# A change to a kernel

A Trainium2 kernel in raw Bass for eight cores. Each change is traced through the code before it is run; then its result is given, and at the end why.

## The inputs

From the reference program:

~~~python
kernel_name = 'mk_seq_postln_d1_jaxref_1024_cbb286'
def setup_inputs(seed: int = 0):
    np.random.seed(seed)
    _w = jnp.asarray
    def _L0_attn_setup():
        import jax, jax.numpy as jnp
        import numpy as np
        D_IN, W_POS = (1024, 128)
        POS2_, POS3_, SCR4_ = (144, 272, 403)
        B, S = (4, 4096)
        def _make_params():
            w_q = np.zeros((W_POS + 1, D_IN), dtype=np.float32)
            b_q = -np.ones(W_POS + 1, dtype=np.float32)
            for k in range(W_POS):
                w_q[k, POS3_ + k] = 2.0
            b_q[W_POS] = 1.0
            w_k = np.zeros((W_POS + 1, D_IN), dtype=np.float32)
            b_k = -np.ones(W_POS + 1, dtype=np.float32)
            for k in range(W_POS):
                w_k[k, POS2_ + k] = 2.0
            b_k[W_POS] = 0.0
            w_v = np.zeros((D_IN, D_IN), dtype=np.float32)
            b_v = np.zeros(D_IN, dtype=np.float32)
            b_v[SCR4_] = 1.0
            k_0 = np.zeros(W_POS + 1, dtype=np.float32)
            k_0[W_POS] = float(W_POS - 1)
            v_0 = np.zeros(D_IN, dtype=np.float32)
            return {k: jnp.asarray(v) for k, v in dict(w_q=w_q, b_q=b_q, w_k=w_k, b_k=b_k, w_v=w_v, b_v=b_v, k_0=k_0, v_0=v_0).items()}
        key = jax.random.key(seed)
        inp = {'x': jax.random.normal(key, (B, S, D_IN), dtype=jnp.float32)}
        inp.update(_make_params())
        return inp
    _L0_attn_in = _L0_attn_setup()
    def _L0_ffn_setup():
        import jax, jax.numpy as jnp
        import numpy as np
        ALPHA = 1.0
        key = jax.random.key(seed)
        ks = jax.random.split(key, 7)
        B, S, IN, OUT = (8, 8192, 1024, 1024)
        RANK, DDIM, UDIM = (4, 100, 50)
        return {'hidden_states': jax.random.normal(ks[0], (B, S, IN), dtype=jnp.float32), 'W': jax.random.normal(ks[1], (OUT, IN), dtype=jnp.float32) * 0.02, 'b': jax.random.normal(ks[2], (OUT,), dtype=jnp.float32) * 0.02, 'lora_down': jax.random.normal(ks[3], (RANK, DDIM), dtype=jnp.float32) * 0.1, 'lora_up': jax.random.normal(ks[4], (UDIM, RANK), dtype=jnp.float32) * 0.1, 'down_aux': jax.random.normal(ks[5], (DDIM, IN), dtype=jnp.float32) * 0.03, 'up_aux': jax.random.normal(ks[6], (OUT, UDIM), dtype=jnp.float32) * 0.03}
    _L0_ffn_in = _L0_ffn_setup()
    _d = {
        "L0_attn_x": _L0_attn_in["x"],
        "L0_attn_w_q": _L0_attn_in["w_q"],
        "L0_attn_b_q": _L0_attn_in["b_q"],
        "L0_attn_w_k": _L0_attn_in["w_k"],
        "L0_attn_b_k": _L0_attn_in["b_k"],
        "L0_attn_w_v": _L0_attn_in["w_v"],
        "L0_attn_b_v": _L0_attn_in["b_v"],
        "L0_attn_k_0": _L0_attn_in["k_0"],
        "L0_attn_v_0": _L0_attn_in["v_0"],
        "L0_ffn_W": _L0_ffn_in["W"],
        "L0_ffn_b": _L0_ffn_in["b"],
        "L0_ffn_lora_down": _L0_ffn_in["lora_down"],
        "L0_ffn_lora_up": _L0_ffn_in["lora_up"],
        "L0_ffn_down_aux": _L0_ffn_in["down_aux"],
        "L0_ffn_up_aux": _L0_ffn_in["up_aux"],
    }
    _x0 = _d["L0_attn_x"]
    _d["L0_attn_x"] = jax.random.normal(jax.random.fold_in(jax.random.key(seed), 1), (8, 2048, 1024), dtype=_x0.dtype)
    del _x0
    return _d
~~~

## The kernel

This version passes the check below. Lines that stand in the diff are not repeated here, as marked.

~~~python
import numpy as np
import ml_dtypes
import concourse.bass as bass
import concourse.mybir as mybir
from concourse.bass_utils import run_bass_kernel_spmd
F32 = mybir.dt.float32
BF16 = mybir.dt.bfloat16
AX = mybir.AxisListType.X
OP = mybir.AluOpType
AF = mybir.ActivationFunctionType
S = 2048
D = 1024
NT = 16
ND = 8
# ... lines 15 to 31 stand in the diff
    v0b_d = nc.dram_tensor("v0b", [128, D], F32, kind="ExternalInput")
    bb_d = nc.dram_tensor("bb", [128, D], F32, kind="ExternalInput")
    WT_d = nc.dram_tensor("WT", [D, D], F32, kind="ExternalInput")
    da_d = nc.dram_tensor("da", [100, D], F32, kind="ExternalInput")
    uaT_d = nc.dram_tensor("uaT", [50, D], F32, kind="ExternalInput")
    ldT_d = nc.dram_tensor("ldT", [100, 4], F32, kind="ExternalInput")
# ... lines 38 to 46 stand in the diff
    def region(nbytes):
        off = top[0]
        top[0] += (nbytes + 31) // 32 * 32
        return off
    XT = at("XT", ND * S, BF16, region(ND * S * 2))
# ... lines 52 to 59 stand in the diff
    QT = at("QT", S, BF16, region(S * 2))
    KT = at("KT", S, BF16, region(S * 2))
    QR = at("QR", S, BF16, region(S * 2))
    KE = at("KE", 512, BF16, region(1024))
    P = [at(f"p{i}", S, BF16, region(S * 2)) for i in range(2)]
    o_we = region(ND * D * 2)
    WEFF = at("WEFF", ND * D, BF16, o_we)
    WQS = at("WQS", ND * WQ, F32, o_we)
    X1B = [at(f"x1b{i}", D, BF16, region(D * 2)) for i in range(2)]
    o_x1t = region(4 * D * 2)
    X1T = [at(f"x1t{i}", D, BF16, o_x1t + i * D * 2) for i in range(4)]
    DAB = at("DAB", D, BF16, o_x1t)
    UAB = at("UAB", D, BF16, o_x1t + D * 2)
    BVB = at("BVB", D, F32, region(D * 4))
    V0B = at("V0B", D, F32, region(D * 4))
    BB = at("BB", D, F32, region(D * 4))
    VT = at("VT", D, F32, region(D * 4))
    AB = at("AB", D, BF16, region(D * 2))
    UB = at("UB", D, BF16, region(D * 2))
    LDB = at("LDB", 4, BF16, region(32))
    LUB = at("LUB", 4, BF16, region(32))
    SEL = at("SEL", 512, BF16, region(1024))
    WZ = at("WZ", 512, BF16, region(1024))
    K0M = at("K0M", 1, BF16, region(32))
    K0E = at("K0E", 1, BF16, region(32))
    BCOL = at("BCOL", 3, F32, region(32))
    EPSC = at("EPSC", 1, F32, region(32))
    M2 = at("M2", 32, F32, region(128))
    NM = at("NM", 16, F32, region(64))
    PS = at("PS", 16, F32, region(64))
# ... lines 90 to 95 stand in the diff
    LN1 = at("LN1", 16, F32, region(64))
    R1 = at("R1", 16, F32, region(64))
    NM1 = at("NM1", 16, F32, region(64))
    MV2 = at("MV2", 32, F32, region(128))
    MN2 = at("MN2", 16, F32, region(64))
    LN2 = at("LN2", 16, F32, region(64))
    R2 = at("R2", 16, F32, region(64))
    NM2 = at("NM2", 16, F32, region(64))
    assert top[0] <= nc.sbuf_usable_end, top[0]
    PB = nc.alloc_psum_tensor("PB", [128, 4096], F32)
# ... lines 106 to 115 stand in the diff
    q_pt = [sem(f"q_pt{i}") for i in range(2)]
    q_x1t = [sem(f"q_x1t{i}") for i in range(2)]
    q_x = [sem(f"q_x{i}") for i in range(NT)]
    q_out = [sem(f"q_out{i}") for i in range(NS)]
# ... lines 120 to 166 stand in the diff
                if j >= 4:
                    sy.wait_ge(t_pv, 2 * (j - 4) + 2)
                sy.dma_start_transpose(PT[j % 4][:, :].rearrange("p (c q) -> p c q", c=NT),
                                       P[j % 2][:, :]).then_inc(q_pt[j % 2], 16)
            def store(k):
                if k < NT - 1:
                    sy.wait_ge(a_out, k + 1)
                    sy.dma_start(out_d[k * 128:(k + 1) * 128, :],
                                 RING[k % NS][:, :]).then_inc(q_out[k % NS], 16)
                else:
                    for n in range(2):
                        sy.wait_ge(a_out, k + 1 + n)
                        sy.dma_start(out_d[k * 128:(k + 1) * 128, n * 512:(n + 1) * 512],
                                     RING[k % NS][:, n * 512:(n + 1) * 512]
                                     ).then_inc(q_out[k % NS], 16)
            p_transpose(0)
            p_transpose(1)
            for i in range(NT):
                if i >= 3:
                    store(i - 3)
                if 4 <= i < 12:
                    sy.wait_ge(q_out[i - 4], 16)
                    sy.dma_start(RING[i - 4][:, :],
                                 x_d[(i + 4) * 128:(i + 5) * 128, :]).then_inc(q_x[i + 4], 16)
                if i + 2 < NT:
                    p_transpose(i + 2)
                sy.wait_ge(a_x1b, i + 1)
                if i >= 4:
                    sy.wait_ge(t_ffn, 2 * (i - 4) + 2)
                sy.dma_start_transpose(X1T[i % 4][:, :].rearrange("p (c q) -> p c q", c=ND),
                                       X1B[i % 2][:, :]).then_inc(q_x1t[i % 2], 16)
            for k in range(NT - 3, NT):
                store(k)
            for r in range(NS):
                sy.wait_ge(q_out[r], 48 if r == NS - 1 else 32)
        @blk.tensor
        def _(te):
# ... lines 204 to 234 stand in the diff
                    ik = te.matmul(bank(bk), WQK[:, c * WQ + 128:c * WQ + 256], rhs,
                                   start=(c == 0), stop=(c == ND - 1))
                iq.then_inc(t_qk, 1)
                ik.then_inc(t_qk, 1)
            def vmm(u, c):
                t, n = VU[u]
                return te.matmul(bank(VBANK[u]),
# ... lines 242 to 264 stand in the diff
                    ins = vmm(u, c)
                ins.then_inc(t_v, 1)
            def e2():
                te.wait_ge(a_qk, 6)
                for c in range(ND):
                    for n in range(4):
                        ins = te.matmul(PB[32 * n:32 * n + 32, 0:512],
                                        WQK[:, c * WQ + 256:c * WQ + 288],
                                        XT[:, c * S + n * 512:c * S + (n + 1) * 512],
                                        start=(c == 0), stop=(c == ND - 1),
                                        tile_position=(0, 32 * n))
                ins.then_inc(t_e2, 1)
            def spread_q():
                te.wait_ge(a_e2, 1)
                te.wait_ge(q_sel, 16)
                for n in range(4):
                    ins = te.matmul(bank(n), SEL[:, n * 128:(n + 1) * 128], KE[:, :],
                                    start=True, stop=True)
                ins.then_inc(t_qr, 1)
            def sinks():
                te.wait_ge(a_lora, 1)
                te.wait_ge(q_k0, 32)
                for j in range(NT):
                    te.matmul(PB[:, j:j + 1], QT[:, j * 128:(j + 1) * 128],
                              K0M[:, :], start=True, stop=False)
                    ins = te.matmul(PB[:, j:j + 1], QR[0:2, j * 128:(j + 1) * 128],
                                    K0E[0:2, :], start=False, stop=True)
                ins.then_inc(t_sink, 1)
            def lora():
                te.wait_ge(a_qr, 1)
                te.wait_ge(q_lora, 64)
                for n in range(2):
                    te.matmul(PB[0:4, n * 512:(n + 1) * 512], LDB[0:100, :],
                              DAB[0:100, n * 512:(n + 1) * 512], start=True, stop=True)
                for n in range(2):
                    ins = te.matmul(PB[0:4, (2 + n) * 512:(3 + n) * 512], LUB[0:50, :],
                                    UAB[0:50, n * 512:(n + 1) * 512], start=True, stop=True)
                ins.then_inc(t_lora, 1)
            def scores(j):
                if j == 0:
                    te.wait_ge(v_sink, 1)
                else:
                    te.wait_ge(a_exp, j)
                for n in range(4):
                    te.matmul(bank(n), QT[:, j * 128:(j + 1) * 128],
                              KT[:, n * 512:(n + 1) * 512], start=True, stop=False)
                for n in range(4):
                    ins = te.matmul(bank(n), QR[32 * n:32 * n + 2, j * 128:(j + 1) * 128],
                                    KE[32 * n:32 * n + 2, :], start=False, stop=True,
                                    tile_position=(32 * n, 0))
                ins.then_inc(t_s, 1)
            def ct(c):
                if c == 0:
                    te.wait_ge(a_lora, 1)
                    te.wait_ge(v_v, 24)
                else:
                    te.wait_ge(v_weff, c)
                for n in range(2):
                    ins = te.matmul(bank(6 + n), AB[0:4, c * 128:(c + 1) * 128],
                                    UB[0:4, n * 512:(n + 1) * 512], start=True, stop=True)
                ins.then_inc(t_ct, 1)
            def pv(i, n):
                if n == 0:
                    te.wait_ge(q_pt[i % 2], 16 * (i // 2 + 1))
                te.wait_ge(v_y, 2 * (i - 1) + n + 1) if i >= 1 else te.wait_ge(v_v, 31 + n)
                for c in range(NT):
                    ins = te.matmul(bank(4 + n), PT[i % 4][:, c * 128:(c + 1) * 128],
                                    VH[:, c * D + n * 512:c * D + (n + 1) * 512],
                                    start=(c == 0), stop=(c == NT - 1))
                ins.then_inc(t_pv, 1)
            def ffn(i, n):
                if n == 0:
                    te.wait_ge(q_x1t[i % 2], 16 * (i // 2 + 1))
                if i == 0:
                    te.wait_ge(v_weff, ND)
                else:
                    te.wait_ge(v_z, 2 * (i - 1) + n + 1)
                for c in range(ND):
                    ins = te.matmul(bank(6 + n), X1T[i % 4][:, c * 128:(c + 1) * 128],
                                    WEFF[:, c * D + n * 512:c * D + (n + 1) * 512],
                                    start=(c == 0), stop=(c == ND - 1))
# ... lines 346 to 359 stand in the diff
            vunit(19)
            vunit(20)
            spread_q()
            vunit(21)
            vunit(22)
            lora()
            vunit(23)
            vunit(24)
            sinks()
            vunit(25)
            ct(0)
            scores(0)
            vunit(26)
            ct(1)
            vunit(27)
            vunit(28)
            scores(1)
            vunit(29)
            ct(2)
            vunit(30)
            ct(3)
            vunit(31)
            for i in range(NT):
                if i + 2 < NT:
                    scores(i + 2)
                pv(i, 0)
                if i < 2:
                    ct(4 + 2 * i)
                pv(i, 1)
                if i < 2:
                    ct(5 + 2 * i)
                else:
                    ffn(i - 2, 0)
                    ffn(i - 2, 1)
            for i in range(NT - 2, NT):
                ffn(i, 0)
                ffn(i, 1)
        @blk.vector
# ... lines 398 to 423 stand in the diff
                ve.drain()
                ve.tensor_reduce(NM[:, j:j + 1], M2[:, 2 * j:2 * j + 2], axis=AX, op=OP.max,
                                 negate=True).then_inc(v_nm, 1)
            def row_sum(j):
                ve.wait_ge(a_ps, j + 1)
# ... lines 429 to 435 stand in the diff
                if n == 0:
                    ve.wait_ge(g_xs, i + 1)
                ve.scalar_tensor_tensor(RING[i % NS][:, sl], bank(4 + n), RLH[:, i:i + 1],
                                        RING[i % NS][:, sl], OP.mult, OP.add).then_inc(v_y, 1)
                ve.drain()
                ve.bn_stats(ST[:, 6 * n:6 * n + 6], RING[i % NS][:, sl])
            def aggr1(i):
                ve.drain()
                ve.bn_aggr(MV1[:, 2 * i:2 * i + 2], ST[:, 0:12])
                ve.drain()
                ve.tensor_scalar_mul(MN1[:, i:i + 1], MV1[:, 2 * i:2 * i + 1],
                                     -1.0).then_inc(v_ag1, 1)
            def weff(c):
                ve.wait_ge(t_ct, c + 1)
                if c == 0:
                    ve.wait_ge(q_w, 128)
                ve.tensor_tensor(WEFF[:, c * D:(c + 1) * D], bank(6, 2),
                                 WEFF[:, c * D:(c + 1) * D], OP.add).then_inc(v_weff, 1)
            def z_half(i, n):
                sl = slice(n * 512, (n + 1) * 512)
                ve.wait_ge(t_ffn, 2 * i + n + 1)
                if n == 0:
                    ve.wait_ge(g_yb, i + 1)
                ve.tensor_tensor(RING[i % NS][:, sl], RING[i % NS][:, sl], bank(6 + n),
                                 OP.add).then_inc(v_z, 1)
                ve.drain()
                ve.bn_stats(ST[:, 12 + 6 * n:18 + 6 * n], RING[i % NS][:, sl])
            def aggr2(i):
                ve.drain()
                ve.bn_aggr(MV2[:, 2 * i:2 * i + 2], ST[:, 12:24])
                ve.drain()
# ... lines 467 to 484 stand in the diff
                           PB[:, 0:NT]).then_inc(v_sink, 1)
            vevac(25)
            weff(0)
            smax(0)
            vevac(26)
            weff(1)
            row_sum(0)
            vevac(27)
            vevac(28)
            smax(1)
            vevac(29)
            weff(2)
            vevac(30)
            weff(3)
            row_sum(1)
            vevac(31)
            for i in range(NT):
                if i + 2 < NT:
                    smax(i + 2)
                y_half(i, 0)
                if i < 2:
                    weff(4 + 2 * i)
                if i + 2 < NT:
                    row_sum(i + 2)
                y_half(i, 1)
                aggr1(i)
                if i < 2:
                    weff(5 + 2 * i)
                else:
                    z_half(i - 2, 0)
                    z_half(i - 2, 1)
                    aggr2(i - 2)
            for i in range(NT - 2, NT):
                z_half(i, 0)
                z_half(i, 1)
                aggr2(i)
# ... lines 521 to 541 stand in the diff
                    ac.wait_ge(q_bcol, 16)
                ac.wait_ge(t_qk, 2 * sc + 2)
                ac.activation(QT[:, sc * 512:(sc + 1) * 512], bank(bq), AF.Identity,
                              bias=BCOL[:, 0:1], scale=1.0).then_inc(a_qk, 1)
                ac.activation(KT[:, sc * 512:(sc + 1) * 512], bank(bk), AF.Identity,
                              bias=BCOL[:, 1:2], scale=1.0).then_inc(a_qk, 1)
            def pexp(j):
                ac.wait_ge(v_nm, j + 1)
                if j >= 2:
                    ac.wait_ge(q_pt[j % 2], 16 * (j // 2))
                ac.activation(P[j % 2][:, :], bank(0, 4), AF.Exp, bias=NM[:, j:j + 1], scale=1.0,
                              accum_out=LACC[:, j:j + 1]).then_inc(a_exp, 1)
                ac.activation(PS[:, j:j + 1], M2[:, 2 * j + 1:2 * j + 2], AF.Exp,
                              bias=NM[:, j:j + 1], scale=1.0).then_inc(a_ps, 1)
            def rstd1(i):
                ac.wait_ge(v_ag1, i + 1)
                ac.activation(LN1[:, i:i + 1], MV1[:, 2 * i + 1:2 * i + 2], AF.Ln,
                              bias=EPSC[:, :], scale=1.0).then_inc(a_ln1, 1)
                ac.wait_ge(a_ln1, i + 1)
                ac.activation(R1[:, i:i + 1], LN1[:, i:i + 1], AF.Exp,
                              scale=-0.5).then_inc(a_r1, 1)
                ac.wait_ge(a_r1, i + 1)
                ac.activation(NM1[:, i:i + 1], MN1[:, i:i + 1], AF.Copy,
                              scale=R1[:, i:i + 1]).then_inc(a_n1, 1)
            def x1b(i):
                ac.wait_ge(a_n1, i + 1)
                if i >= 2:
                    ac.wait_ge(q_x1t[i % 2], 16 * (i // 2))
                ac.activation(X1B[i % 2][:, :], RING[i % NS][:, :], AF.Identity,
                              bias=NM1[:, i:i + 1], scale=R1[:, i:i + 1]).then_inc(a_x1b, 1)
            def rstd2(i):
                ac.wait_ge(v_ag2, i + 1)
                ac.activation(LN2[:, i:i + 1], MV2[:, 2 * i + 1:2 * i + 2], AF.Ln,
                              bias=EPSC[:, :], scale=1.0).then_inc(a_ln2, 1)
                ac.wait_ge(a_ln2, i + 1)
                ac.activation(R2[:, i:i + 1], LN2[:, i:i + 1], AF.Exp,
                              scale=-0.5).then_inc(a_r2, 1)
                ac.wait_ge(a_r2, i + 1)
                ac.activation(NM2[:, i:i + 1], MN2[:, i:i + 1], AF.Copy,
                              scale=R2[:, i:i + 1]).then_inc(a_n2, 1)
            def norm2(i):
                ac.wait_ge(a_n2, i + 1)
                if i < NT - 1:
                    ac.activation(RING[i % NS][:, :], RING[i % NS][:, :], AF.Identity,
                                  bias=NM2[:, i:i + 1], scale=R2[:, i:i + 1]).then_inc(a_out, 1)
                else:
                    for n in range(2):
                        sl = slice(n * 512, (n + 1) * 512)
                        ac.activation(RING[i % NS][:, sl], RING[i % NS][:, sl], AF.Identity,
# ... lines 591 to 606 stand in the diff
            ac.wait_ge(t_qr, 1)
            ac.activation(QR[:, :], bank(0, 4), AF.Copy).then_inc(a_qr, 1)
            ac.wait_ge(t_lora, 1)
            ac.activation(AB[0:4, :], PB[0:4, 0:1024], AF.Copy)
            ac.activation(UB[0:4, :], PB[0:4, 1024:2048], AF.Copy).then_inc(a_lora, 1)
            pexp(0)
            pexp(1)
            ac.wait_ge(v_init, 2)
            for i in range(NT):
                if i >= 3:
                    rstd2(i - 3)
                    norm2(i - 3)
                if i + 2 < NT:
                    pexp(i + 2)
                rstd1(i)
                x1b(i)
            for i in range(NT - 3, NT):
                rstd2(i)
                norm2(i)
        @blk.gpsimd
# ... lines 627 to 635 stand in the diff
            g.dma_start(DAB[0:100, :], da_d[:, :]).then_inc(q_lora, 16)
            g.dma_start(UAB[0:50, :], uaT_d[:, :]).then_inc(q_lora, 16)
            g.dma_start(LDB[0:100, :], ldT_d[:, :]).then_inc(q_lora, 16)
            g.dma_start(LUB[0:50, :], lu_d[:, :]).then_inc(q_lora, 16)
            for i in range(NS):
                g.dma_start(RING[i][:, :], x_d[i * 128:(i + 1) * 128, :]).then_inc(q_x[i], 16)
            def add_sink(i):
                g.wait_ge(v_rl, i + 1)
# ... lines 644 to 651 stand in the diff
            def add_bias(i):
                g.wait_ge(a_x1b, i + 1)
                g.tensor_scalar(RING[i % NS][:, :], RING[i % NS][:, :], R1[:, i:i + 1],
                                NM1[:, i:i + 1], OP.mult, OP.add).then_inc(g_x1, 1)
                g.wait_ge(g_x1, i + 1)
# ... lines 657 to 662 stand in the diff
                if i >= 1:
                    add_bias(i - 1)
                if i + 1 < NT:
                    add_sink(i + 1)
# ... lines 667 to 672 stand in the diff
    bq = np.asarray(inp["L0_attn_b_q"], dtype=np.float32)
    wk = np.asarray(inp["L0_attn_w_k"], dtype=np.float32)
    bk = np.asarray(inp["L0_attn_b_k"], dtype=np.float32)
    wv = np.asarray(inp["L0_attn_w_v"], dtype=np.float32)
    bv = np.asarray(inp["L0_attn_b_v"], dtype=np.float32)
    k0 = np.asarray(inp["L0_attn_k_0"], dtype=np.float32)
    v0 = np.asarray(inp["L0_attn_v_0"], dtype=np.float32)
    W = np.asarray(inp["L0_ffn_W"], dtype=np.float32)
    b = np.asarray(inp["L0_ffn_b"], dtype=np.float32)
    ld = np.asarray(inp["L0_ffn_lora_down"], dtype=np.float32)
    lu = np.asarray(inp["L0_ffn_lora_up"], dtype=np.float32)
    da = np.asarray(inp["L0_ffn_down_aux"], dtype=np.float32)
    ua = np.asarray(inp["L0_ffn_up_aux"], dtype=np.float32)
    wqkT = np.zeros((D, WQ), dtype=np.float32)
    wqkT[:, 0:128] = wq[:128].T
    wqkT[:, 128:256] = wk[:128].T
    wqkT[:, 256] = wq[128]
    wqkT[:, 257] = wk[128]
    bcols = np.zeros((128, 3), dtype=np.float32)
    bcols[:, 0] = bq[:128]
    bcols[:, 1] = bk[:128]
    bcols[0::32, 2] = bq[128]
    bcols[1::32, 2] = bk[128]
    sel = np.zeros((128, 512), dtype=ml_dtypes.bfloat16)
    for n in range(4):
        sel[32 * n, n * 128 + 1:(n + 1) * 128:32] = 1.0
# ... lines 699 to 706 stand in the diff
        v0b=np.ascontiguousarray(np.tile(v0[None, :], (128, 1))),
        bb=np.ascontiguousarray(np.tile(b[None, :], (128, 1))),
        WT=np.ascontiguousarray(W.T),
        da=np.ascontiguousarray(da),
        uaT=np.ascontiguousarray(ua.T),
        ldT=np.ascontiguousarray(ld.T),
        lu=np.ascontiguousarray(lu),
        sel=sel,
    )
    if "nc" not in _NC_CACHE:
        _NC_CACHE["nc"] = build_nc()
    nc = _NC_CACHE["nc"]
    in_maps = []
# ... lines 720 to 726 stand in the diff
    return out.astype(np.float32)
~~~

## The check

Each version is built for the chip and then run in the instruction-level simulator with its race detector on. The run must end, and the outputs must be finite and agree with the reference within bounds. A version can fail by a data race, a semaphore race, a deadlock, NaN or inf, wrong values, a read of memory that it has not written, or a refusal by the build. The simulator fills memory that was never written with NaN and refuses most reads of bytes that still belong to an earlier tile.

## Change 1, to the kernel above

~~~diff
--- before.py
+++ after.py
@@ -15,17 +15,19 @@
 EPS = 1e-5
 WQ = 288
 NS = 8
-NWARM = 30
-VU = [(t, n) for t in range(NT) for n in range(2)]
-VBANK = [2, 3, 4, 5, 6, 7, 0, 1] + [4 + u % 4 for u in range(16)] + [4 + u % 2 for u in range(8)]
+NWARM = 18
+NFILL = 4
+VU = ([(t, 0) for t in range(8)] + [(t, 1) for t in range(8)]
+      + [(t, n) for t in range(8, NT) for n in range(2)])
+VBANK = [u % 8 for u in range(16)] + [4 + u % 4 for u in range(8)] + [4 + u % 2 for u in range(8)]
 VPREV = [max([p for p in range(u) if VBANK[p] == VBANK[u]], default=-1) for u in range(32)]
 def build_nc():
     nc = bass.Bass("TRN2", target_bir_lowering=False)
     x_d = nc.dram_tensor("x", [S, D], F32, kind="ExternalInput")
-    xT_d = nc.dram_tensor("xT", [D, S], F32, kind="ExternalInput")
-    wqkT_d = nc.dram_tensor("wqkT", [D, WQ], F32, kind="ExternalInput")
+    xP_d = nc.dram_tensor("xP", [16, 128, 1024], F32, kind="ExternalInput")
+    wqkP_d = nc.dram_tensor("wqkP", [2, 128, 4 * WQ], F32, kind="ExternalInput")
     bcols_d = nc.dram_tensor("bcols", [128, 3], F32, kind="ExternalInput")
-    wvT_d = nc.dram_tensor("wvT", [D, D], F32, kind="ExternalInput")
+    wvP_d = nc.dram_tensor("wvP", [8, 128, 1024], F32, kind="ExternalInput")
     bvb_d = nc.dram_tensor("bvb", [128, D], F32, kind="ExternalInput")
     k0m_d = nc.dram_tensor("k0m", [128, 1], F32, kind="ExternalInput")
     k0e_d = nc.dram_tensor("k0e", [2, 1], F32, kind="ExternalInput")
@@ -38,9 +40,6 @@
     lu_d = nc.dram_tensor("lu", [50, 4], F32, kind="ExternalInput")
     sel_d = nc.dram_tensor("sel", [128, 512], BF16, kind="ExternalInput")
     out_d = nc.dram_tensor("out", [S, D], F32, kind="ExternalOutput")
-    xT_v = xT_d.rearrange("(c p) s -> p c s", p=128)
-    wqkT_v = wqkT_d.rearrange("(c p) s -> p c s", p=128)
-    wvT_v = wvT_d.rearrange("(c p) s -> p c s", p=128)
     top = [16512]
     def at(name, cols, dt, off):
         return nc.alloc_sbuf_tensor_at(name, [128, cols], dt, offset=off)
@@ -52,8 +51,7 @@
     WV = at("WV", ND * D, BF16, region(ND * D * 2))
     WQK = at("WQK", ND * WQ, BF16, region(ND * WQ * 2))
     o_stg = region(49152)
-    STG0 = [at(f"stga{i}", 1024, F32, o_stg + i * 4096) for i in range(4)]
-    STG = [at(f"stg{i}", 2048, F32, o_stg + i * 8192) for i in range(6)]
+    STG = [at(f"stg{i}", 1024, F32, o_stg + i * 4096) for i in range(12)]
     PT = [at(f"pt{i}", S, BF16, o_stg + i * 4096) for i in range(4)]
     RING = [at(f"ring{i}", D, F32, o_stg + 16384 + i * 4096) for i in range(NS)]
     VH = at("VH", NT * D, BF16, region(NT * D * 2))
@@ -90,6 +88,7 @@
     LACC = at("LACC", 16, F32, region(64))
     LS = at("LS", 16, F32, region(64))
     RLH = at("RLH", 16, F32, region(64))
+    PSN = at("PSN", 16, F32, region(64))
     ST = at("ST", 24, F32, region(96))
     MV1 = at("MV1", 32, F32, region(128))
     MN1 = at("MN1", 16, F32, region(64))
@@ -106,10 +105,9 @@
     def bank(b, n=1):
         return PB[:, b * 512:(b + n) * 512]
     sem = nc.alloc_semaphore
-    q_wqk = [sem(f"q_wqk{i}") for i in range(4)]
-    q_x0 = [sem(f"q_x0{i}") for i in range(4)]
-    q_wv = [sem(f"q_wv{i}") for i in range(4)]
-    q_xc = [sem(f"q_xc{i}") for i in range(6)]
+    q_wqk = [sem(f"q_wqk{i}") for i in range(2)]
+    q_xp = [sem(f"q_xp{i}") for i in range(16)]
+    q_wv = [sem(f"q_wv{i}") for i in range(8)]
     q_bcol, q_bvb, q_v0b, q_bb, q_k0, q_sel = (
         sem(n) for n in ("q_bcol", "q_bvb", "q_v0b", "q_bb", "q_k0", "q_sel"))
     q_lora, q_w = sem("q_lora"), sem("q_w")
@@ -120,47 +118,44 @@
     t_qk, t_e2, t_qr, t_sink, t_v, t_s = (
         sem(n) for n in ("t_qk", "t_e2", "t_qr", "t_sink", "t_v", "t_s"))
     t_lora, t_ct, t_pv, t_ffn = (sem(n) for n in ("t_lora", "t_ct", "t_pv", "t_ffn"))
-    v_init, v_x0, v_wv, v_xc, v_v, v_sink, v_nm = (
-        sem(n) for n in ("v_init", "v_x0", "v_wv", "v_xc", "v_v", "v_sink", "v_nm"))
+    v_init, v_xp, v_wv, v_v, v_sink, v_nm = (
+        sem(n) for n in ("v_init", "v_xp", "v_wv", "v_v", "v_sink", "v_nm"))
     v_rl, v_y, v_ag1, v_weff, v_z, v_ag2 = (
         sem(n) for n in ("v_rl", "v_y", "v_ag1", "v_weff", "v_z", "v_ag2"))
-    a_wqk, a_wv, a_xc, a_qk, a_e2, a_qr, a_exp, a_ps = (
-        sem(n) for n in ("a_wqk", "a_wv", "a_xc", "a_qk", "a_e2", "a_qr", "a_exp", "a_ps"))
+    a_wqk, a_wv, a_xp, a_qk, a_e2, a_qr, a_exp, a_ps = (
+        sem(n) for n in ("a_wqk", "a_wv", "a_xp", "a_qk", "a_e2", "a_qr", "a_exp", "a_ps"))
     a_lora, a_ln1, a_r1, a_n1, a_x1b, a_ln2, a_r2, a_n2, a_out = (
         sem(n) for n in ("a_lora", "a_ln1", "a_r1", "a_n1", "a_x1b", "a_ln2", "a_r2", "a_n2",
                          "a_out"))
-    g_vt, g_xs, g_x1, g_yb = (sem(n) for n in ("g_vt", "g_xs", "g_x1", "g_yb"))
+    g_dv, g_vt, g_xs, g_x1, g_yb = (sem(n) for n in ("g_dv", "g_vt", "g_xs", "g_x1", "g_yb"))
     with nc.Block() as blk:
         @blk.sync
         def _(sy):
-            for p in range(4):
-                sy.dma_start(WQS[:, 2 * p * WQ:(2 * p + 2) * WQ].rearrange("p (c w) -> p c w", c=2),
-                             wqkT_v[:, 2 * p:2 * p + 2, :]).then_inc(q_wqk[p], 16)
-                sy.dma_start(STG0[p][:, :].rearrange("p (c w) -> p c w", c=2),
-                             xT_v[:, 2 * p:2 * p + 2, 0:512]).then_inc(q_x0[p], 16)
-            for p in range(4):
-                sy.dma_start(STG[2 + p][:, :].rearrange("p (c w) -> p c w", c=2),
-                             wvT_v[:, 2 * p:2 * p + 2, :]).then_inc(q_wv[p], 16)
+            def load_x(k, slot):
+                sy.dma_start(STG[slot][:, :], xP_d[k, :, :]).then_inc(q_xp[k], 16)
+            def load_wv(k, slot):
+                sy.dma_start(STG[slot][:, :], wvP_d[k, :, :]).then_inc(q_wv[k], 16)
+            for p in range(4):
+                load_x(p, p)
+                load_wv(p, 4 + p)
+            for p in range(4):
+                load_x(4 + p, 8 + p)
+            for p in range(4):
+                sy.wait_ge(a_xp, p + 1)
+                load_wv(4 + p, p)
+            for h in range(2):
+                sy.dma_start(WQS[:, 4 * h * WQ:4 * (h + 1) * WQ],
+                             wqkP_d[h, :, :]).then_inc(q_wqk[h], 16)
             sy.dma_start(BCOL[:, :], bcols_d[:, :]).then_inc(q_bcol, 16)
-            sy.dma_start(BVB[:, :], bvb_d[:, :]).then_inc(q_bvb, 16)
-            def load_x(sc, h):
-                sy.dma_start(STG[2 * sc - 2 + h][:, :].rearrange("p (c w) -> p c w", c=4),
-                             xT_v[:, 4 * h:4 * h + 4, sc * 512:(sc + 1) * 512]
-                             ).then_inc(q_xc[2 * sc - 2 + h], 16)
-            sy.wait_ge(v_x0, 2)
-            load_x(1, 0)
-            sy.wait_ge(v_x0, 4)
-            load_x(1, 1)
-            sy.wait_ge(v_wv, 1)
-            load_x(2, 0)
-            sy.wait_ge(a_wv, 1)
-            load_x(2, 1)
-            sy.wait_ge(v_wv, 2)
-            load_x(3, 0)
-            sy.wait_ge(a_wv, 2)
-            load_x(3, 1)
+            for p in range(4):
+                sy.wait_ge(v_wv, p + 1)
+                load_x(8 + p, 4 + p)
+            for p in range(4):
+                sy.wait_ge(v_xp, p + 1)
+                load_x(12 + p, 8 + p)
             sy.dma_start(SEL[:, :], sel_d[:, :]).then_inc(q_sel, 16)
             sy.dma_start(V0B[:, :], v0b_d[:, :]).then_inc(q_v0b, 16)
+            sy.dma_start(BVB[:, :], bvb_d[:, :]).then_inc(q_bvb, 16)
             sy.dma_start(BB[:, :], bb_d[:, :]).then_inc(q_bb, 16)
             def p_transpose(j):
                 sy.wait_ge(a_exp, j + 1)
@@ -204,31 +199,20 @@
             def warm(n):
                 for _ in range(n):
                     te.matmul(bank(7), WZ[:, 0:128], WZ[:, :], start=True, stop=True)
-            def qk0():
-                for p in range(4):
-                    te.wait_ge(a_wqk, p + 1)
-                    te.wait_ge(v_x0, p + 1)
-                    for c in (2 * p, 2 * p + 1):
-                        rhs = XT[:, c * S:c * S + 512]
-                        iq = te.matmul(bank(0), WQK[:, c * WQ:c * WQ + 128], rhs,
-                                       start=(c == 0), stop=(c == ND - 1))
-                        ik = te.matmul(bank(1), WQK[:, c * WQ + 128:c * WQ + 256], rhs,
-                                       start=(c == 0), stop=(c == ND - 1))
-                iq.then_inc(t_qk, 1)
-                ik.then_inc(t_qk, 1)
             def qk(sc):
                 bq, bk = (2, 3) if sc % 2 == 1 else (0, 1)
-                if sc == 1:
-                    te.wait_ge(v_v, 2)
+                if sc == 0:
+                    te.wait_ge(a_wqk, 2)
+                    te.wait_ge(v_v, 10)
+                elif sc == 1:
+                    te.wait_ge(v_v, 12)
                 elif sc == 2:
-                    te.wait_ge(v_v, 8)
-                else:
-                    te.wait_ge(a_qk, 2 * (sc - 2) + 2)
+                    te.wait_ge(a_xp, 8)
+                    te.wait_ge(a_qk, 2)
+                else:
+                    te.wait_ge(v_xp, 8)
+                    te.wait_ge(a_qk, 4)
                 for c in range(ND):
-                    if c == 0:
-                        te.wait_ge(v_xc, sc)
-                    if c == 4:
-                        te.wait_ge(a_xc, sc)
                     rhs = XT[:, c * S + sc * 512:c * S + (sc + 1) * 512]
                     iq = te.matmul(bank(bq), WQK[:, c * WQ:c * WQ + 128], rhs,
                                    start=(c == 0), stop=(c == ND - 1))
@@ -242,23 +226,40 @@
                                  XT[:, c * S + t * 128:c * S + (t + 1) * 128],
                                  WV[:, c * D + n * 512:c * D + (n + 1) * 512],
                                  start=(c == 0), stop=(c == ND - 1))
+            def vblocks(us, p):
+                if p < 3:
+                    for c in (2 * p, 2 * p + 1):
+                        for u in us:
+                            vmm(u, c)
+                else:
+                    for u in us:
+                        vmm(u, 6)
+                        vmm(u, 7).then_inc(t_v, 1)
             def vfirst():
-                for p in range(3):
-                    if p % 2 == 0:
-                        te.wait_ge(v_wv, p // 2 + 1)
+                for p in range(4):
+                    te.wait_ge(a_xp, p + 1)
+                    te.wait_ge(v_wv, p + 1)
+                    vblocks(range(0, 4), p)
+                    if p < 3:
+                        warm(NFILL)
+                for p in range(4):
+                    te.wait_ge(v_xp, p + 1)
+                    vblocks(range(4, 8), p)
+                for p in range(4):
+                    te.wait_ge(a_wv, p + 1)
+                    if p == 0:
+                        for c in (0, 1):
+                            for u in range(8, 12):
+                                if c == 0:
+                                    te.wait_ge(v_v, u - 7)
+                                vmm(u, c)
+                        for c in (0, 1):
+                            for u in range(12, 16):
+                                if c == 0:
+                                    te.wait_ge(v_v, u - 7)
+                                vmm(u, c)
                     else:
-                        te.wait_ge(a_wv, p // 2 + 1)
-                    for c in (2 * p, 2 * p + 1):
-                        for u in range(6):
-                            vmm(u, c)
-                        if p == 0 and c == 0:
-                            te.wait_ge(a_qk, 2)
-                        for u in (6, 7):
-                            vmm(u, c)
-                te.wait_ge(a_wv, 2)
-                for u in range(8):
-                    vmm(u, 6)
-                    vmm(u, 7).then_inc(t_v, 1)
+                        vblocks(range(8, 16), p)
             def vunit(u):
                 te.wait_ge(v_v, VPREV[u] + 1)
                 for c in range(ND):
@@ -346,14 +347,12 @@
                 ins.then_inc(t_ffn, 1)
             te.wait_ge(v_init, 1)
             warm(NWARM)
-            qk0()
             vfirst()
+            qk(0)
             qk(1)
-            for u in range(8, 16):
-                vunit(u)
+            vunit(16)
             qk(2)
-            for u in range(16, 18):
-                vunit(u)
+            vunit(17)
             qk(3)
             vunit(18)
             e2()
@@ -398,26 +397,25 @@
         def _(ve):
             ve.memset(WZ[:, :], 0.0).then_inc(v_init, 1)
             ve.memset(EPSC[:, :], EPS / 4).then_inc(v_init, 1)
-            def cast_x0(p):
-                ve.wait_ge(q_x0[p], 16)
+            def cast_wv(k):
+                h, p = divmod(k, 4)
+                ve.wait_ge(q_wv[k], 16)
                 ve.tensor_copy(
-                    XT[:, :].rearrange("p (c w) -> p c w", c=ND)[:, 2 * p:2 * p + 2, 0:512],
-                    STG0[p][:, :].rearrange("p (c w) -> p c w", c=2)).then_inc(v_x0, 1)
-            def cast_wv(p):
-                ve.wait_ge(q_wv[p], 16)
-                ve.tensor_copy(WV[:, 2 * p * D:(2 * p + 2) * D], STG[2 + p][:, :]).then_inc(v_wv, 1)
-            def cast_xc(sc):
-                ve.wait_ge(q_xc[2 * sc - 2], 16)
+                    WV[:, :].rearrange("p (c w) -> p c w",
+                                       c=ND)[:, 2 * p:2 * p + 2, h * 512:(h + 1) * 512],
+                    STG[4 + k][:, :].rearrange("p (c w) -> p c w", c=2)).then_inc(v_wv, 1)
+            def cast_x(k, slot):
+                sc, p = divmod(k, 4)
+                ve.wait_ge(q_xp[k], 16)
                 ve.tensor_copy(
                     XT[:, :].rearrange("p (c w) -> p c w",
-                                       c=ND)[:, 0:4, sc * 512:(sc + 1) * 512],
-                    STG[2 * sc - 2][:, :].rearrange("p (c w) -> p c w", c=4)).then_inc(v_xc, 1)
+                                       c=ND)[:, 2 * p:2 * p + 2, sc * 512:(sc + 1) * 512],
+                    STG[slot][:, :].rearrange("p (c w) -> p c w", c=2)).then_inc(v_xp, 1)
             def vevac(u):
                 t, n = VU[u]
                 ve.wait_ge(t_v, u + 1)
-                ve.tensor_tensor(VH[:, t * D + n * 512:t * D + (n + 1) * 512],
-                                 bank(VBANK[u]), BVB[:, n * 512:(n + 1) * 512],
-                                 OP.add).then_inc(v_v, 1)
+                ve.tensor_copy(VH[:, t * D + n * 512:t * D + (n + 1) * 512],
+                               bank(VBANK[u])).then_inc(v_v, 1)
             def smax(j):
                 ve.wait_ge(t_s, j + 1)
                 ve.reduce_max(M2[:, 2 * j:2 * j + 1], bank(0, 4), axis=AX)
@@ -429,7 +427,10 @@
                 ve.tensor_scalar(LS[:, j:j + 1], LACC[:, j:j + 1], PS[:, j:j + 1], 2.0,
                                  OP.add, OP.mult)
                 ve.drain()
-                ve.reciprocal(RLH[:, j:j + 1], LS[:, j:j + 1]).then_inc(v_rl, 1)
+                ve.reciprocal(RLH[:, j:j + 1], LS[:, j:j + 1])
+                ve.drain()
+                ve.tensor_tensor(PSN[:, j:j + 1], PS[:, j:j + 1], RLH[:, j:j + 1],
+                                 OP.mult).then_inc(v_rl, 1)
             def y_half(i, n):
                 sl = slice(n * 512, (n + 1) * 512)
                 ve.wait_ge(t_pv, 2 * i + n + 1)
@@ -467,18 +468,15 @@
                 ve.tensor_scalar_mul(MN2[:, i:i + 1], MV2[:, 2 * i:2 * i + 1],
                                      -1.0).then_inc(v_ag2, 1)
             for p in range(4):
-                cast_x0(p)
-            cast_wv(0)
-            cast_wv(2)
-            ve.wait_ge(q_bvb, 16)
-            cast_xc(1)
-            for u in range(0, 8):
+                cast_wv(p)
+            for p in range(4):
+                cast_x(4 + p, 8 + p)
+                vevac(p)
+            for u in range(4, 16):
                 vevac(u)
-            cast_xc(2)
-            for u in range(8, 12):
-                vevac(u)
-            cast_xc(3)
-            for u in range(12, 25):
+            for p in range(4):
+                cast_x(12 + p, 8 + p)
+            for u in range(16, 25):
                 vevac(u)
             ve.wait_ge(t_sink, 1)
             ve.tensor_copy(M2[:, :].rearrange("p (j k) -> p j k", k=2)[:, :, 1],
@@ -521,21 +519,25 @@
         @blk.scalar
         def _(ac):
             ac.preload_act_table_set("natural_log_exp_and_others")
-            def cast_wqk(p):
-                ac.wait_ge(q_wqk[p], 16)
-                ac.activation(WQK[:, 2 * p * WQ:(2 * p + 2) * WQ],
-                              WQS[:, 2 * p * WQ:(2 * p + 2) * WQ], AF.Copy).then_inc(a_wqk, 1)
-            def cast_wv(p):
-                ac.wait_ge(q_wv[p], 16)
-                ac.activation(WV[:, 2 * p * D:(2 * p + 2) * D], STG[2 + p][:, :],
-                              AF.Copy).then_inc(a_wv, 1)
-            def cast_xc(sc):
-                ac.wait_ge(q_xc[2 * sc - 1], 16)
+            def cast_wqk(h):
+                ac.wait_ge(q_wqk[h], 16)
+                ac.activation(WQK[:, 4 * h * WQ:4 * (h + 1) * WQ],
+                              WQS[:, 4 * h * WQ:4 * (h + 1) * WQ], AF.Copy).then_inc(a_wqk, 1)
+            def cast_wv(k):
+                h, p = divmod(k, 4)
+                ac.wait_ge(q_wv[k], 16)
+                ac.activation(
+                    WV[:, :].rearrange("p (c w) -> p c w",
+                                       c=ND)[:, 2 * p:2 * p + 2, h * 512:(h + 1) * 512],
+                    STG[p][:, :].rearrange("p (c w) -> p c w", c=2), AF.Copy).then_inc(a_wv, 1)
+            def cast_x(k, slot):
+                sc, p = divmod(k, 4)
+                ac.wait_ge(q_xp[k], 16)
                 ac.activation(
                     XT[:, :].rearrange("p (c w) -> p c w",
-                                       c=ND)[:, 4:8, sc * 512:(sc + 1) * 512],
-                    STG[2 * sc - 1][:, :].rearrange("p (c w) -> p c w", c=4),
-                    AF.Copy).then_inc(a_xc, 1)
+                                       c=ND)[:, 2 * p:2 * p + 2, sc * 512:(sc + 1) * 512],
+                    STG[slot][:, :].rearrange("p (c w) -> p c w", c=2),
+                    AF.Copy).then_inc(a_xp, 1)
             def qk_evac(sc):
                 bq, bk = (2, 3) if sc % 2 == 1 else (0, 1)
                 if sc == 0:
@@ -591,16 +593,15 @@
                                       bias=NM2[:, i:i + 1],
                                       scale=R2[:, i:i + 1]).then_inc(a_out, 1)
             for p in range(4):
-                cast_wqk(p)
-            qk_evac(0)
-            cast_wv(1)
-            cast_wv(3)
-            cast_xc(1)
-            qk_evac(1)
-            cast_xc(2)
-            cast_xc(3)
-            qk_evac(2)
-            qk_evac(3)
+                cast_x(p, p)
+            for p in range(4):
+                cast_wv(4 + p)
+            for h in range(2):
+                cast_wqk(h)
+            for p in range(4):
+                cast_x(8 + p, 4 + p)
+            for sc in range(4):
+                qk_evac(sc)
             ac.wait_ge(t_e2, 1)
             ac.activation(KE[:, :], bank(0), AF.Identity,
                           bias=BCOL[:, 2:3], scale=1.0).then_inc(a_e2, 1)
@@ -627,9 +628,9 @@
         def _(g):
             g.dma_start(K0M[:, :], k0m_d[:, :]).then_inc(q_k0, 16)
             g.dma_start(K0E[0:2, :], k0e_d[:, :]).then_inc(q_k0, 16)
-            g.wait_ge(a_wqk, 4)
-            g.wait_ge(v_xc, 3)
-            g.wait_ge(a_xc, 3)
+            g.wait_ge(a_wqk, 2)
+            g.wait_ge(v_xp, 8)
+            g.wait_ge(a_xp, 8)
             for c in range(ND):
                 g.dma_start(WEFF[:, c * D:(c + 1) * D],
                             WT_d[c * 128:(c + 1) * 128, :]).then_inc(q_w, 16)
@@ -644,8 +645,8 @@
                 g.wait_ge(q_x[i], 16)
                 if i >= 1:
                     g.wait_ge(g_xs, i)
-                g.tensor_scalar(VT[:, :], V0B[:, :], PS[:, i:i + 1], RLH[:, i:i + 1],
-                                OP.mult, OP.mult).then_inc(g_vt, 1)
+                g.scalar_tensor_tensor(VT[:, :], V0B[:, :], PSN[:, i:i + 1], BVB[:, :],
+                                       OP.mult, OP.add).then_inc(g_vt, 1)
                 g.wait_ge(g_vt, i + 1)
                 g.tensor_tensor(RING[i % NS][:, :], RING[i % NS][:, :], VT[:, :],
                                 OP.add).then_inc(g_xs, 1)
@@ -657,6 +658,11 @@
                 g.tensor_tensor(RING[i % NS][:, :], RING[i % NS][:, :], BB[:, :],
                                 OP.add).then_inc(g_yb, 1)
             g.wait_ge(q_v0b, 16)
+            g.wait_ge(q_bvb, 16)
+            g.tensor_tensor(V0B[:, :], V0B[:, :], BVB[:, :], OP.subtract).then_inc(g_dv, 1)
+            g.wait_ge(g_dv, 1)
+            g.tensor_scalar(BVB[:, :], BVB[:, :], 0.5, None, OP.mult).then_inc(g_dv, 1)
+            g.wait_ge(g_dv, 2)
             g.wait_ge(q_bb, 16)
             add_sink(0)
             for i in range(NT):
@@ -667,6 +673,9 @@
             add_bias(NT - 1)
     return nc
 _NC_CACHE = {}
+def pieces(a, blocks):
+    v = a.reshape(blocks, 512, 4, 2, 128).transpose(0, 2, 4, 3, 1)
+    return np.ascontiguousarray(v.reshape(blocks * 4, 128, 1024))
 def kernel(**inp):
     x = np.ascontiguousarray(np.asarray(inp["L0_attn_x"], dtype=np.float32))
     wq = np.asarray(inp["L0_attn_w_q"], dtype=np.float32)
@@ -699,8 +708,10 @@
     k0e = np.zeros((2, 1), dtype=np.float32)
     k0e[1, 0] = k0[128]
     common = dict(
-        wqkT=wqkT, bcols=bcols,
-        wvT=np.ascontiguousarray(wv.T),
+        wqkP=np.ascontiguousarray(
+            wqkT.reshape(2, 4, 128, WQ).transpose(0, 2, 1, 3).reshape(2, 128, 4 * WQ)),
+        bcols=bcols,
+        wvP=pieces(wv, 2),
         bvb=np.ascontiguousarray(np.tile(bv[None, :], (128, 1))),
         k0m=np.ascontiguousarray(k0[:128, None]),
         k0e=k0e,
@@ -720,7 +731,7 @@
     for core in range(8):
         m = dict(common)
         m["x"] = np.ascontiguousarray(x[core])
-        m["xT"] = np.ascontiguousarray(x[core].T)
+        m["xP"] = pieces(x[core], 4)
         in_maps.append(m)
     res = run_bass_kernel_spmd(nc, in_maps, core_ids=list(range(8)))
     out = np.stack([np.asarray(res.results[core]["out"]) for core in range(8)], axis=0)
~~~

### Trace

1. The hunks in order.
 - Constants: `NWARM` is 18, `NFILL` is 4, and `VU` and `VBANK` are new.
 - DRAM: `xP`, `wqkP`, `wvP` replace the transposed inputs.
 - SBUF: `STG` becomes 12 slots of 4096 bytes; `PSN` adds 64 bytes.
 - Semaphores: `q_xp`, `q_wv`, `v_xp`, `a_xp`, `g_dv`.
 - Sync: new load order over `STG` and `WQS`; the `BVB` load moves later.
 - Tensor: `qk0` goes, `qk` has new waits, `vfirst` has three phases, and the main order becomes `qk(0)`, `qk(1)`, `vunit(16)`, `qk(2)`, `vunit(17)`, `qk(3)`.
 - Vector: new casts, `vevac` is a plain copy, `row_sum` writes `PSN`.
 - Scalar: new casts into `XT`, `WV`, `WQK`.
 - GpSimd: new waits before `WEFF` and `RING`; `add_sink` uses `PSN` and `BVB`.
 - Host: `pieces` and new maps.

2. Unit tables. `VU[0..7]` is (0..7, 0), `VU[8..15]` is (0..7, 1), `VU[16]` is (8,0), `VU[17]` is (8,1), `VU[31]` is (15,1). `VBANK` is 0..7 twice, then 4,5,6,7 twice, then 4,5 repeated. So `VPREV[16]` = 12, `VPREV[17]` = 13, `VPREV[24]` = 20.

3. Staging reuse: can a load overwrite a slot still being read? Slots 0..3 hold x pieces 0..3, read by Scalar; `load_wv(4 + p, p)` waits `a_xp >= p + 1`. Slots 4..7 hold wv pieces 0..3, read by Vector; `load_x(8 + p, 4 + p)` waits `v_wv >= p + 1`. Slots 8..11 hold x pieces 4..7; `load_x(12 + p, 8 + p)` waits `v_xp >= p + 1`. The casts name the same slots: `STG[4 + k]` on Vector, `STG[p]` on Scalar for k = 4 + p. Each slot is released by its own reader.

4. RING lies over slots 4..11 and PT over slots 0..3. GpSimd loads RING after `g.wait_ge(v_xp, 8)` and `g.wait_ge(a_xp, 8)`, which cover both readers of slots 4..11. WEFF lies over WQS, released by `a_wqk >= 2`. The first write of PT follows `a_exp >= 1`, which Scalar posts long after its wv casts. Space grows by 64 bytes, as 12 × 4096 is the old 49152.

5. First tensor phase. For p = 0 the PE waits `a_xp >= 1` and `v_wv >= 1`, then runs units 0..3 on chunks 0 and 1 in banks 0..3. `warm(NFILL)` writes bank 7, used by no open group. At p = 3 units 0..3 post `t_v` 1..4. The second phase waits `v_xp` 1..4; Vector's `cast_x(4 + p, 8 + p)` comes before `vevac(p)`, so p = 1 needs only `t_v >= 1`, already posted. No cycle.

6. Third phase. Unit 8 waits `v_v >= 1` for bank 0, unit 11 waits 4, unit 12 waits 5, unit 15 waits 8. Vector evacuates in unit order. Groups interleave only across different banks, so a `start` clears no neighbour's bits: the Trainium skill's PSUM page confines that clear to one bank and the quadrants written. Does `wv` half 1 arrive? `a_wv >= p + 1` covers each piece.

7. `qk(0)` uses banks 0 and 1, last read by vevac 8 and 9, and waits `v_v >= 10`; its weights wait `a_wqk >= 2`. Columns 0..511 of each XT chunk come from x pieces 0..3, already waited for as `a_xp >= 4`. `qk(1)` uses banks 2 and 3 with `v_v >= 12`, and pieces 4..7 are covered by `v_xp >= 4`. Both are ordered.

8. Now `vunit(16)`, which stands before `qk(2)`. Its only wait is `te.wait_ge(v_v, VPREV[u] + 1)`, that is `v_v >= 13`, which frees bank 4. `vmm(16, c)` has t = 8 and reads `XT[:, c * S + t * 128:...]`, columns 1024..1151 of each chunk. Those columns belong to sc = 2, pieces 8..11. The writer is Scalar: `cast_x(8 + p, 4 + p)`, posting `a_xp` 5..8. Is the tensor queue already past `a_xp >= 8` there?

9. List the tensor waits up to that point: `v_init` 1; `a_xp` 1..4; `v_wv` 1..4; `v_xp` 1..4; `a_wv` 1..4; `v_v` 1..8; `a_wqk` 2; `v_v` 10, 12, 13. The first `te.wait_ge(a_xp, 8)` is inside `qk(2)`, the call after. On Scalar the order is four x casts, four wv casts, two wqk casts, then `cast_x(8..11)`. So `a_wqk >= 2` proves that the wqk casts ended, not `cast_x(8..11)`.

10. Could `v_v >= 13` carry the missing order through Vector? Its work before vevac 12 is `cast_wv(0..3)`, `cast_x(4..7)` and vevac 0..11, waiting on `q_wv`, `q_xp[4..7]` and `t_v`. None depends on `a_xp` above 4. `t_v >= 13` comes from the PE itself, whose wait list is step 9. The Sync loads of pieces 8..11 wait on `v_wv` and post `q_xp`, which only Scalar consumes. No chain closes it: the writes of XT columns 1024..1535 on Scalar and the PE reads of 1024..1151 are unordered. In the version before, the sc = 2 waits of `qk(2)` preceded unit 16; the reorder puts unit 16 ahead of its replacement wait.

11. Could this show instead as a read of unwritten XT? That needs the casts to be late. Pieces 8..11 are requested once wv pieces 0..3 are cast, while the PE still has `vfirst`, `qk(0)` and `qk(1)` to run, over 150 wide matmuls. Scalar probably finishes in time, so the values may be right while the order is missing.

12. The remaining places. `vunit(17)` follows `qk(2)`, so its columns are covered. Units 24 and up (t ≥ 12) follow `qk(3)`, which waits `v_xp >= 8`. `qk(2)` needs `a_qk >= 2`, and Scalar's qk_evac(0) comes after casts that depend only on loads, so no cycle. `e2` waits `a_qk >= 6`, which frees bank 0.

13. Arithmetic: RLH is 1/(2L), PSN is PS·RLH, and VT is (v0 − bv)·PSN + bv/2. With unbiased VH this equals the old biased sum plus sink. PSN is written before `v_rl`, which `add_sink` awaits; the in-place `V0B` and `BVB` updates are ordered by `g_dv` 1 and 2. `pieces` yields [piece, partition, 2, 512], as the casts expect.

14. The forecast is a data race on XT between Scalar's `cast_x(8..11)` and `vunit(16)`, missing on every schedule; a read of unwritten XT is possible only if the casts run late.

Verdict before the run: it fails with a data race (chance of passing: 4 in 100).

### Result

The version was refused by the build.

~~~text
ValueError: I-2931: Engine Pool is invalid for TensorScalarPtr instruction. Must be DVE. A scalar_tensor_tensor runs only on the Vector engine (DVE), and the compiler refuses the program. Use nc.vector.scalar_tensor_tensor
  line 728, in kernel: _NC_CACHE["nc"] = build_nc()
  line 627, in build_nc: @blk.gpsimd
  line 667, in _: add_sink(0)
  line 648, in add_sink: g.scalar_tensor_tensor(VT[:, :], V0B[:, :], PSN[:, i:i + 1], BVB[:, :],
~~~

## Trying a fix

The message says that `scalar_tensor_tensor` runs only on the Vector engine. Its chain is line 667, `add_sink(0)`, and line 648, where the change put `g.scalar_tensor_tensor(VT[:, :], V0B[:, :], PSN[:, i:i + 1], BVB[:, :], ...)` in the GpSimd block. Step 13 checked its arithmetic but not its engine. A repair can form `V0B * PSN + BVB` with operations that Pool takes: a `tensor_scalar` product, then a `tensor_tensor` add, each awaited. Moving the work to Vector would need new cross-engine ordering. `g_vt` then gains two per tile, so its waits become `2 * i + 1` and `2 * i + 2`. The refusal also hides the race of steps 8 to 10: `vunit(16)` reads XT written by `cast_x(8..11)`; `te.wait_ge(a_xp, 8)` before it supplies that order.

~~~diff
--- before.py
+++ after.py
@@ -351,4 +351,5 @@
             qk(0)
             qk(1)
+            te.wait_ge(a_xp, 8)
             vunit(16)
             qk(2)
@@ -646,7 +647,9 @@
                 if i >= 1:
                     g.wait_ge(g_xs, i)
-                g.scalar_tensor_tensor(VT[:, :], V0B[:, :], PSN[:, i:i + 1], BVB[:, :],
-                                       OP.mult, OP.add).then_inc(g_vt, 1)
-                g.wait_ge(g_vt, i + 1)
+                g.tensor_scalar(VT[:, :], V0B[:, :], PSN[:, i:i + 1], None,
+                                OP.mult).then_inc(g_vt, 1)
+                g.wait_ge(g_vt, 2 * i + 1)
+                g.tensor_tensor(VT[:, :], VT[:, :], BVB[:, :], OP.add).then_inc(g_vt, 1)
+                g.wait_ge(g_vt, 2 * i + 2)
                 g.tensor_tensor(RING[i % NS][:, :], RING[i % NS][:, :], VT[:, :],
                                 OP.add).then_inc(g_xs, 1)
~~~

Both Pool operations have forms used in the same block, and the counts on `g_vt` are 1 and 2 for tile 0, up to 32 for tile 15. The sum keeps its value, and no space is added. The new tensor wait needs only Scalar casts that depend on loads and Vector's wv casts, so it closes no cycle. The remaining risk is a fault in the reordered phases that the refusal hid; their banks and slots recount cleanly. Chance of passing: 88 in 100.

The patched version passed the check.

The run confirms that the build takes a `tensor_scalar` and a `tensor_tensor` on Pool here, and that the check passes; the patched version was not run on a chip. The patch cures the refusal. It gives up the fused instruction: each tile now has one more Pool operation and wait. The wait on `a_xp` matches the four pieces that `vunit(16)` reads, but no run tested that hunk alone. The printed code shows no other place to mend.

## Why change 1 failed

The rule comes from the message: a scalar_tensor_tensor runs only on the Vector engine, wherever its operands lie. Before the change, `add_sink` issued a `tensor_scalar` with `PS` and `RLH`, which Pool takes, and the bias was added on Vector in `vevac`, so no Pool instruction had to combine a per-partition scalar with a second tensor.

On a chip. The build refuses this version, so no program exists and nothing reaches a chip.

The trace in hindsight. Step 13 is true as far as it goes, but it stops short. It tested the values of `VT` and the order of `PSN`, `V0B` and `BVB`, not whether Pool may issue the new instruction. Step 1 had only noted that `add_sink` uses `PSN` and `BVB`, not that the instruction changed. The printed code gave a warning: its Pool compute lines used only `tensor_scalar` and `tensor_tensor`, while the one other `scalar_tensor_tensor` stood in `y_half` on `ve`. That hints at the limit; the rule itself is in the message.

Steps 8 to 10 hold on recount. The patched version has the order that they miss, since the wait for 8 now precedes `vunit(16)`. No run shows that race in the failing version, because a build refusal comes before any race. The forecast in step 14 and the verdict therefore named the wrong failure.

To carry over. When a change gives an engine a kind of instruction that it did not issue before, by a fusion or by a move from another engine, check that this engine accepts it before checking its arithmetic or its waits.
